# A change to a kernel

A Trainium2 kernel in Tile for eight cores. Each change is traced through the code before it is run; then its result is given, and at the end why.

## The inputs

From the reference program:

~~~python
kernel_name = 'mk_seq_preln_d1_jaxref_r8_60cff7'
_drawn_inputs = setup_float32
def setup_float32(seed: int=0):
    np.random.seed(seed)
    _w = jnp.asarray
    def _L0_attn_setup():
        import jax, jax.numpy as jnp
        import numpy as np
        D_MODEL, D_STATE, BATCH, SEQ_LEN = (128, 64, 4, 512)
        key = jax.random.key(0)
        k1, k2, k3, k4 = jax.random.split(key, 4)
        x = jax.random.normal(k1, (BATCH, SEQ_LEN, D_MODEL), dtype=jnp.float32)
        A = jax.random.normal(k2, (D_STATE, D_STATE), dtype=jnp.float32) * 0.01
        B = jax.random.normal(k3, (D_STATE, D_MODEL), dtype=jnp.float32) * 0.01
        C = jax.random.normal(k4, (D_MODEL, D_STATE), dtype=jnp.float32) * 0.01
        D = jnp.ones((D_MODEL,), dtype=jnp.float32)
        return {'x': x, 'A': A, 'B': B, 'C': C, 'D': D}
    _L0_attn_in = _L0_attn_setup()
    def _L0_ffn_setup():
        import jax, jax.numpy as jnp
        import numpy as np
        B, S, H, F, E = (1, 256, 128, 256, 8)
        def _swiglu(x, wg, wu, wd):
            return jax.nn.silu(x @ wg.T) * (x @ wu.T) @ wd.T
        key = jax.random.key(0)
        ks = jax.random.split(key, 8)
        sc = 1.0 / np.sqrt(H)
        scf = 1.0 / np.sqrt(F)
        return {'hidden_states': jax.random.normal(ks[0], (B, S, H), jnp.float32), 'gate_w': jax.random.normal(ks[1], (E, H), jnp.float32) * sc, 'shared_gate': jax.random.normal(ks[2], (F, H), jnp.float32) * sc, 'shared_up': jax.random.normal(ks[3], (F, H), jnp.float32) * sc, 'shared_down': jax.random.normal(ks[4], (H, F), jnp.float32) * scf, 'r_gate': jax.random.normal(ks[5], (E, F, H), jnp.float32) * sc, 'r_up': jax.random.normal(ks[6], (E, F, H), jnp.float32) * sc, 'r_down': jax.random.normal(ks[7], (E, H, F), jnp.float32) * scf}
    _L0_ffn_in = _L0_ffn_setup()
    _d = {'L0_attn_x': _L0_attn_in['x'], 'L0_attn_A': _L0_attn_in['A'], 'L0_attn_B': _L0_attn_in['B'], 'L0_attn_C': _L0_attn_in['C'], 'L0_attn_D': _L0_attn_in['D'], 'L0_ffn_gate_w': _L0_ffn_in['gate_w'], 'L0_ffn_shared_gate': _L0_ffn_in['shared_gate'], 'L0_ffn_shared_up': _L0_ffn_in['shared_up'], 'L0_ffn_shared_down': _L0_ffn_in['shared_down'], 'L0_ffn_r_gate': _L0_ffn_in['r_gate'], 'L0_ffn_r_up': _L0_ffn_in['r_up'], 'L0_ffn_r_down': _L0_ffn_in['r_down']}
    _x0 = _d['L0_attn_x']
    _d['L0_attn_x'] = jax.random.normal(jax.random.fold_in(jax.random.key(0), 1), (16, 512, 128), dtype=_x0.dtype)
    del _x0
    return _d
def setup_float32(seed=0):
    import zlib
    import numpy as np
    out = dict(_drawn_inputs(seed))
    spreads = {'L0_attn_D': (1.0, 0.2)}
    factors = {'L0_attn_A': 35.827, 'L0_attn_B': 4.788, 'L0_attn_C': 4.686}
    for name, (base, spread) in spreads.items():
        noise = np.random.default_rng([zlib.crc32(name.encode()), seed]).standard_normal(out[name].shape)
        drawn = base * np.exp(spread * noise) if base else spread * noise
        out[name] = jnp.asarray(drawn.astype(out[name].dtype))
    for name, factor in factors.items():
        out[name] = (out[name] * factor).astype(out[name].dtype)
    return out
def setup_inputs():
    return {k: jnp.asarray(v).astype(jnp.bfloat16) for k, v in setup_float32(0).items()}
~~~

## The kernel

This version passes the check below.

~~~python
from concourse import bass, mybir
from concourse.libnrt import (
    PhysicalAddress,
    get_dma_mask_from_physical,
    logical_to_physical_core_id,
)
BF = mybir.dt.bfloat16
F16 = mybir.dt.float16
F32 = mybir.dt.float32
I32 = mybir.dt.int32
AF = mybir.ActivationFunctionType
OP = mybir.AluOpType
AX = mybir.AxisListType
ET = mybir.EngineType
NE = 8
CAP = 64
CORES = 8
SHIFT = 319
BIG = 2048
def input_shard_spec():
    eight = ("core_a", "core_b", "hbm")
    four = ("core_b", "hbm")
    return {"L0_attn_x": (eight, None, None)} | {
        n: (four, None, None) for n in ("L0_ffn_r_gate", "L0_ffn_r_up", "L0_ffn_r_down")}
def phys_of(lg, node):
    return logical_to_physical_core_id(lg % 128, node, trn_type="TRN2")
def die_of(arm):
    rank = arm.logical % CORES
    base = arm.logical - rank
    first = rank - rank % 4
    return rank, base, first, [phys_of(base + first + i, arm.node_id_4) for i in range(4)]
def sent_by(arm):
    return sum(bin(get_dma_mask_from_physical(arm.pa.phys, to)).count("1") for to in die_of(arm)[3])
def kernel(tc, ins, outs):
    nc = tc.nc
    V, S, G, T, Y = nc.vector, nc.scalar, nc.gpsimd, nc.tensor, nc.sync
    x_in = ins["L0_attn_x"]
    out = outs[0]
    with (
        tc.sbuf_pool(name="sb", bufs=1) as sb,
        tc.tile_pool(name="psf", bufs=6, space=bass.MemoryType.PSUM) as psf,
        tc.tile_pool(name="psx", bufs=1, space=bass.MemoryType.PSUM) as psx,
        tc.sbuf_pool(name="rot", bufs=3) as rot,
    ):
        def st(name, shape, dt=BF):
            return sb.tile(shape, dt, name=name, tag=name)
        cnt = [0]
        def ps(dt=F32):
            cnt[0] += 1
            t = psf.tile([128, 512], F32, name=f"ps{cnt[0]}", tag="t")
            return t[:] if dt == F32 else t[:].bitcast(dt)
        x_sb = st("x_sb", [128, 2, 2, 2, 128])
        epst = st("epst", [128, 1], F32)
        G.memset(epst[:], 1e-5)
        warm = st("warm", [128, 1], F32)
        for k, q in ((0, Y), (1, S)):
            q.dma_start(
                out=x_sb[:, k].rearrange("p s j d -> p s (j d)"),
                in_=x_in[:, k * 256:(k + 1) * 256, :].rearrange("s (p j) d -> p s (j d)", j=2),
            )
        S.activation(warm[:], epst[:], AF.Sqrt, bias=epst[:], scale=1.0)
        own = st("own", [128, 2, 3, 256])
        for i, nm in enumerate(("L0_ffn_r_gate", "L0_ffn_r_up")):
            Y.dma_start(out=own[:, :, i], in_=ins[nm][:, :, :].rearrange("e (p j) h -> p e (j h)", j=2))
        Y.dma_start(out=own[:, :, 2], in_=ins["L0_ffn_r_down"][:, :, :].rearrange("e h f -> h e f"))
        Bn = st("Bn", [64, 128])
        Y.dma_start(out=Bn[:], in_=ins["L0_attn_B"][:, :])
        A = ins["L0_attn_A"]
        acol = st("acol", [128, 1])
        Y.dma_start(out=acol[:], in_=bass.AP(getattr(A, "tensor", A), 0, [[0, 2], [65, 64], [1, 1]]))
        Dcol = st("Dcol", [128, 1])
        Y.dma_start(out=Dcol[:], in_=ins["L0_attn_D"][:].rearrange("(p o) -> p o", o=1))
        C = ins["L0_attn_C"]
        Cn = st("Cn", [128, 128])
        Y.dma_start(out=Cn[:].rearrange("p (i c) -> p i c", i=2), in_=bass.AP(getattr(C, "tensor", C), 0, [[64, 128], [0, 2], [1, 64]]))
        gwn = st("gwn", [8, 128])
        Y.dma_start(out=gwn[:], in_=ins["L0_ffn_gate_w"][:, :])
        shr = st("shr", [128, 3, 256])
        for i, nm in enumerate(("L0_ffn_shared_gate", "L0_ffn_shared_up")):
            Y.dma_start(out=shr[:, i], in_=ins[nm][:, :].rearrange("(p j) h -> p (j h)", j=2))
        Y.dma_start(out=shr[:, 2], in_=ins["L0_ffn_shared_down"][:, :])
        mhalf = st("mhalf", [128, 4], F32)
        G.memset(mhalf[:], -0.5)
        ones = st("ones", [128, 128])
        G.memset(ones[:], 1.0)
        onesh = st("onesh", [128, 128], F16)
        G.memset(onesh[:], 1.0)
        CTb = st("CTb", [128, 2, 128])
        identb = st("identb", [128, 128], BF)
        G.affine_select(identb[:], ones[:], [[-1, 128]], OP.is_equal, 0.0, base=0, channel_multiplier=1)
        identh = st("identh", [128, 128], F16)
        G.affine_select(identh[:], onesh[:], [[-1, 128]], OP.is_equal, 0.0, base=0, channel_multiplier=1)
        us = st("us", [128, 128])
        w1 = st("w1", [128, 128])
        eoff = st("eoff", [128, 2, 8])
        ei = st("ei", [128, 2, 8], I32)
        iota = st("iota", [128, 8, CAP], F16)
        iota2 = st("iota2", [128, 8, CAP], F16)
        ioi = st("ioi", [128, 8, CAP], I32)
        npi = st("npi", [128, 1], I32)
        npm = st("npm", [128, 1], F32)
        def consts_late():
            G.memset(CTb[:], 0.0)
            G.affine_select(us[:], ones[:], [[1, 128]], OP.is_gt, 0.0, base=0, channel_multiplier=-1)
            G.affine_select(w1[:], us[:], [[-1, 128]], OP.not_equal, -float(BIG), base=0, channel_multiplier=1)
            G.iota(ei[:], [[0, 2], [256, 8]], base=0, channel_multiplier=0)
            G.tensor_copy(eoff[:], ei[:])
            G.iota(ioi[:], [[256, 8], [1, CAP]], base=-BIG, channel_multiplier=0)
            G.tensor_copy(iota[:], ioi[:])
            G.iota(npi[:], [[0, 1]], base=SHIFT, channel_multiplier=-1)
            G.tensor_copy(npm[:], npi[:])
            G.tensor_scalar(npm[64:128], npm[64:128], float(CAP - 256), None, OP.add)
        class LN:
            def __init__(self, nm, n, src, dst):
                self.n, self.src, self.dst = n, src, dst
                self.stt = st(nm + "st", [128, n, 6], F32)
                self.mv = st(nm + "mv", [128, n, 2], F32)
                self.std = st(nm + "std", [128, n], F32)
                self.rstd = st(nm + "rstd", [128, n], F32)
                self.nb = st(nm + "nb", [128, n], F32)
            def stats(self, *js):
                for j in js:
                    V.bn_stats(self.stt[:, j], self.src(j))
            def aggr(self):
                for j in range(self.n):
                    V.bn_aggr(self.mv[:, j], self.stt[:, j])
            def sqrt(self):
                S.activation(self.std[:], self.mv[:, :, 1], AF.Sqrt, bias=epst[:], scale=1.0)
            def recip(self, nb=True):
                V.reciprocal(self.rstd[:], self.std[:])
                if nb:
                    V.scalar_tensor_tensor(self.nb[:], self.mv[:, :, 0], -1.0, self.rstd[:], OP.mult, OP.mult)
            def rsqrt_pool(self):
                G.tensor_scalar(self.std[:], self.mv[:, :, 1], 1e-5, None, OP.add)
                G.tensor_tensor(self.rstd[:], self.std[:], mhalf[:, 0:self.n], OP.pow)
            def nbias_pool(self):
                G.tensor_tensor(self.nb[:], self.mv[:, :, 0], self.rstd[:], OP.mult)
                G.tensor_scalar(self.nb[:], self.nb[:], -1.0, None, OP.mult)
            def nbias(self):
                V.scalar_tensor_tensor(self.nb[:], self.mv[:, :, 0], -1.0, self.rstd[:], OP.mult, OP.mult)
            def apply(self, j, e):
                if e is S:
                    S.activation(self.dst(j), self.src(j), AF.Identity, bias=self.nb[:, j:j + 1], scale=self.rstd[:, j:j + 1])
                else:
                    e.tensor_scalar(self.dst(j), self.src(j), self.mv[:, j, 0:1], self.rstd[:, j:j + 1], OP.subtract, OP.mult)
        xn = st("xn", [128, 2, 4, 128])
        xnT = st("xnT", [128, 2, 2, 256])
        hT = st("hT", [128, 512])
        smallT = st("smallT", [128, 72])
        diagD = st("diagD", [128, 128])
        BT, gwT = smallT[:, 0:64], smallT[:, 64:72]
        X1 = [psx.tile([128, 512], F32, name=f"X1{s}", tag=f"X1{s}") for s in range(2)]
        x2n = st("x2n", [128, 2, 4, 128])
        x2nT = st("x2nT", [128, 2, 512])
        mine = [st(f"mine{i}", [128, 768]) for i in range(2)]
        Wsh = st("Wsh", [128, 768])
        WG = [st(f"WG{i}", [128, 4, 512]) for i in range(2)]
        WD = [st(f"WD{i}", [128, 4, 256]) for i in range(2)]
        def wgu(e, i, b):
            o = i * 256 + b * 128
            return Wsh[:, o:o + 128] if e == 8 else WG[e % 2][:, e // 2, o:o + 128]
        def wdn(e, b):
            o = b * 128
            return Wsh[:, 512 + o:640 + o] if e == 8 else WD[e % 2][:, e // 2, o:o + 128]
        Dc32 = st("Dc32", [128, 1], F32)
        def x1blk(k, m):
            return X1[k][:, m * 128:(m + 1) * 128]
        stp = {}
        def small_b():
            stp[0] = ps(BF)
            T.transpose(stp[0][:, 0:64], Bn[:], identb[0:64, 0:64])
        def small_b_ev():
            S.copy(BT, stp[0][:, 0:64])
        def small_d():
            G.tensor_copy(Dc32[:], Dcol[:])
            G.tensor_scalar(diagD[:], identb[:], Dc32[:, 0:1], None, OP.mult)
        def small_c():
            stp[1] = ps(BF)
            T.transpose(stp[1][:, 0:128], Cn[:], identb[:])
            T.transpose(stp[1][:, 128:136], gwn[:], identb[0:8, 0:8])
        def small_c_ev():
            S.copy(CTb[0:64, 0], stp[1][0:64, 0:128])
            S.copy(CTb[64:128, 1], stp[1][64:128, 0:128])
            S.copy(gwT, stp[1][:, 128:136])
        def x1_init(k):
            T.matmul(X1[k][:], identb[:], x_sb[:, k].rearrange("p s j d -> p (s j d)"), start=True, stop=False,
                     skip_group_check=True)
        xtp = {}
        def xn_T(k, s):
            tp = xtp[k, s] = ps(BF)
            for j in range(2):
                T.transpose(tp[:, j * 128:(j + 1) * 128], xn[:, k, 2 * s + j], identb[:])
        def xn_ev(k, s, e):
            (S.copy if e is S else V.tensor_copy)(xnT[:, k, s].rearrange("d (p j) -> d j p", j=2),
                                                  xtp[k, s][:, 0:256].rearrange("d (j p) -> d j p", j=2))
        bus = {}
        def bu(k):
            b = bus[k] = ps()
            for s in range(2):
                T.matmul(b[64 * s:64 * s + 64, 0:256], BT, xnT[:, k, s], start=True, stop=True)
        def scan(k, lo=0, hi=256):
            c = k * 256 + lo
            V.tensor_tensor_scan(hT[:, c:k * 256 + hi], acol[:, 0:1].to_broadcast([128, hi - lo]), bus[k][:, lo:hi],
                                 0.0 if c == 0 else hT[:, c - 1:c], OP.mult, OP.add)
        def dmm(k):
            for m in range(4):
                T.matmul(x1blk(k, m), xnT[:, k, m // 2].rearrange("d (p j) -> d j p", j=2)[:, m % 2], diagD[:],
                         start=False, stop=False, skip_group_check=True)
        def cmm(k):
            for j in range(2):
                T.matmul(X1[k][:].rearrange("p (s j d) -> p j s d", s=2, j=2)[:, j],
                         hT[:, k * 256:(k + 1) * 256].rearrange("c (p j) -> c j p", j=2)[:, j],
                         CTb[:], start=False, stop=False, skip_group_check=True)
        hots = st("hots", [128, 4, 2, 8])
        class R:
            def __init__(self, q):
                self.q, self.k, self.s = q, q // 2, q % 2
                self.slh = st(f"slh{q}", [128, 2], F16)
                self.slot = st(f"slot{q}", [128, 2], F32)
                self.sc = st(f"sc{q}", [128, 2], F32)
                self.oh = hots[:, q]
                self.mx = st(f"mx{q}", [128, 2], F32)
                self.th = st(f"th{q}", [128, 2], F32)
                self.srow = st(f"srow{q}", [128, 256], F16)
                self.P = st(f"P{q}", [128, 2, 8 * CAP])
                self.PT = st(f"PT{q}", [128, 4, 256])
        def x2_T(r):
            r.bank = ps()
            for j in range(2):
                T.transpose(r.bank.bitcast(BF)[:, j * 128:(j + 1) * 128], x2n[:, r.k, 2 * r.s + j], identb[:])
        def x2_ev(r, e=S):
            (S.copy if e is S else V.tensor_copy)(x2nT[:, r.k, r.s * 256:(r.s + 1) * 256], r.bank.bitcast(BF)[:, 0:256])
        def logits(r):
            for j in range(2):
                o = r.s * 256 + j * 128
                T.matmul(r.bank[:, 128 + j * 8:136 + j * 8], x2nT[:, r.k, o:o + 128], gwT, start=True, stop=True,
                         skip_group_check=True)
        def top(r):
            V.tensor_reduce(r.mx[:], r.bank[:, 128:144].rearrange("p (j e) -> p j e", j=2), AX.X, OP.max)
        def hot(r):
            V.tensor_tensor(r.oh, r.bank[:, 128:144].rearrange("p (j e) -> p j e", j=2),
                            r.mx[:].unsqueeze(2).to_broadcast([128, 2, 8]), OP.is_equal)
        def score(r):
            S.activation(r.th[:], r.mx[:], AF.Tanh, scale=0.5)
        def cums(r):
            r.cum = r.bank[:, 144:160].rearrange("p (j e) -> p j e", j=2)
            T.matmul(r.cum, identb[:], eoff[:], start=True, stop=False, skip_group_check=True)
            T.matmul(r.cum, w1[:], r.oh, start=False, stop=False, skip_group_check=True)
            T.matmul(r.cum[:, 1], ones[:], r.oh[:, 0], start=False, stop=True, skip_group_check=True)
        def slots(r):
            V.tensor_reduce(r.slot[:], r.cum, AX.X, OP.min)
        def slots_h(r, e):
            e.tensor_copy(r.slh[:], r.slot[:])
        def scores(r, e):
            e.tensor_scalar(r.sc[:], r.th[:], 0.5, 0.5, OP.mult, OP.add)
        full = st("full", [1, 1], I32)
        cnb = {}
        def counts():
            cnb[0] = ps()
            for j in range(2):
                T.matmul(cnb[0][0:1, 0:32], ones[:, 0:1], hots[:, :, j], start=(j == 0), stop=(j == 1), skip_group_check=True)
        def flag():
            V.tensor_reduce(full[:], cnb[0][0:1, 0:32], AX.X, OP.max)
        over = {}
        def load_flag():
            over["n"] = nc.values_load(full[0:1, 0:1], engines=[ET.PE, ET.DVE, ET.Activation, ET.Pool, ET.SP], min_val=0,
                                       max_val=256)
        def mkP(r, j, e=V, dst=None, iota=iota):
            e.tensor_scalar((dst or r.P)[:, j], iota[:].rearrange("p e r -> p (e r)"), r.slot[:, j:j + 1], r.sc[:, j:j + 1],
                            OP.is_equal, OP.mult)
        def srows(r, bank=None):
            r.srp = bank or ps()
            for j in range(2):
                T.matmul(r.srp[:, j * 128:(j + 1) * 128], r.slh[:, j:j + 1].to_broadcast([128, 128]), identh[:],
                         start=True, stop=True)
        def srow_ev(r):
            S.activation(r.srow[:], r.srp[:, 0:256], AF.Identity, bias=npm[:], scale=1.0)
        def mkPT(r, c, e=V, dst=None):
            e.tensor_scalar((dst or r.PT)[:, c], r.srow[:], float(512 * c - BIG + SHIFT), None, OP.is_equal)
        def idle(n):
            tp = ps()
            for _ in range(n):
                T.matmul(tp[:, 0:128], ones[:], ones[:], start=True, stop=True)
        wtp = {}
        def w_T(src, w):
            tp = wtp[w] = ps(BF)
            for i in range(2):
                for j in range(2):
                    o = i * 256 + j * 128
                    T.transpose(tp[:, o:o + 128], src[:, i, j * 128:(j + 1) * 128], identb[:])
            for j in range(2):
                o = 512 + j * 128
                T.transpose(tp[:, o:o + 128], src[:, 2].rearrange("d (q j) -> d j q", j=2)[:, j], identb[:])
        def w_ev(w, dst, lo, hi, e=S):
            (S.copy if e is S else V.tensor_copy)(dst[:, lo:hi], wtp[w][:, lo:hi])
        def share(W, lo, sem):
            for arm in tc.SwitchCoreId([ET.Pool], n=512):
                rank, base, first, peers = die_of(arm)
                for i in range(2):
                    for n in (1, 2, 3, 0):
                        to = peers[(rank + n) % 4]
                        pa = PhysicalAddress.from_phys(to)
                        cc.remote_dma(W[i][:, rank - first], mine[i][:, lo:lo + W[i].shape[2]], remote_sem=cc.sems[sem],
                                      pid=pa.pnc, routing_id=pa.rid, local_sem=cc.sems[6],
                                      dma_engine_mask=get_dma_mask_from_physical(arm.pa.phys, to))
                cc.wait_inc(cc.sems[sem], 2 * sent_by(arm), acquire=[w[:] for w in W])
        recv = [st(f"recv{q}", [128, 8, 256]) for q in range(4)]
        class F:
            o, bank, bank2, bank3, part = "", None, None, None, 4
            def __init__(self, q):
                self.q, self.k, self.s = q, q // 2, q % 2
                self.gu, self.rg, self.ra, self.yps = {}, {}, {}, {}
                self.P, self.PT = r[q].P, r[q].PT
        def gather(f, j):
            if j == 0:
                f.gp = f.bank or ps()
            T.matmul(f.gp, x2n[:, f.k, f.s * 2 + j], f.P[:, j], start=(j == 0), stop=(j == 1))
        def gather_ev(f):
            f.xs = rot.tile([128, 8 * CAP], BF, name=f"xs{f.q}", tag="xs" + f.o, bufs=4)
            S.copy(f.xs[:], f.gp)
        def sh_mm(f):
            f.sp = [ps(), ps()]
            for i in range(2):
                for b in range(2):
                    T.matmul(f.sp[i][:, b * 256:(b + 1) * 256], wgu(8, i, b),
                             x2nT[:, f.k, f.s * 256:(f.s + 1) * 256], start=True, stop=True)
        def sh_silu(f):
            f.sg = rot.tile([128, 512], BF, name=f"sg{f.q}", tag="sg", bufs=2)
            S.activation(f.sg[:], f.sp[0], AF.Silu)
        def sh_mul(f):
            f.sa = rot.tile([128, 512], BF, name=f"sa{f.q}", tag="sa", bufs=2)
            V.tensor_tensor(f.sa[:], f.sg[:], f.sp[1], OP.mult)
        def sh_dn(f):
            for j in range(2):
                for b in range(2):
                    T.matmul(x1blk(f.k, f.s * 2 + j), f.sa[:, b * 256 + j * 128:b * 256 + (j + 1) * 128], wdn(8, b),
                             start=False, stop=False, skip_group_check=True)
        def gu_mm(f, h, i):
            f.gu[h, i] = (f.bank if i == 0 else f.bank3) or ps()
            for e4 in range(4):
                e = 4 * h + e4
                for b in range(2):
                    o = (e4 * 2 + b) * CAP
                    T.matmul(f.gu[h, i][:, o:o + CAP], wgu(e, i, b), f.xs[:, e * CAP:(e + 1) * CAP], start=True, stop=True)
        def silu_table():
            S.activation(warm[:], epst[:], AF.Silu)
        def gu_silu(f, h):
            f.rg[h] = rot.tile([128, 512], BF, name=f"rg{f.q}{h}", tag="rg" + f.o, bufs=16)
            S.activation(f.rg[h][:], f.gu[h, 0], AF.Silu)
        def gu_mul(f, h):
            f.ra[h] = rot.tile([128, 512], BF, name=f"ra{f.q}{h}", tag="ra" + f.o, bufs=16)
            V.tensor_tensor(f.ra[h][:], f.rg[h][:], f.gu[h, 1], OP.mult)
        def dn_mm(f, h):
            if h == 0 or f.part == 2:
                f.yp = f.bank2 or ps()
            for c in (2 * h, 2 * h + 1):
                for b in range(2):
                    for e2 in range(2):
                        o = ((c % 2 * 2 + e2) * 2 + b) * CAP
                        T.matmul(f.yp[64 * e2:64 * e2 + 64, c * 128:(c + 1) * 128], f.ra[h][:, o:o + CAP],
                                 wdn(2 * c + e2, b), start=(b == 0), stop=(b == 1), skip_group_check=True)
            f.yps[2 * h // f.part] = f.yp
        def y_ev(f, h=0):
            if h == 0:
                f.y = rot.tile([128, 512], BF, name=f"y{f.q}", tag="y" + f.o, bufs=4)
            lo, hi = h * f.part * 128, (h + 1) * f.part * 128
            S.copy(f.y[:, lo:hi], f.yps[h][:, lo:hi])
        def ungather(f, h=0):
            for c in range(h * f.part, (h + 1) * f.part):
                for j in range(2):
                    T.matmul(x1blk(f.k, f.s * 2 + j), f.PT[:, c, j * 128:(j + 1) * 128], f.y[:, c * 128:(c + 1) * 128],
                             start=False, stop=(c == 3), skip_group_check=True)
        def fin(f):
            S.copy(recv[f.q][:, 0], X1[f.k][:, f.s * 256:(f.s + 1) * 256])
        def overflow():
            banks = ps(), ps(), ps()
            V.tensor_copy(iota2[:], iota[:])
            with tc.For_i(0, 256 // CAP - 1, 1):
                V.tensor_scalar(iota2[:], iota2[:], float(CAP), None, OP.add)
                for q in range(4):
                    V.tensor_scalar(r[q].srow[:], r[q].srow[:], -float(CAP), None, OP.add)
                    f = F(q)
                    f.o, f.q = "o", f"o{q}"
                    f.bank, f.bank2, f.bank3 = banks
                    f.P = rot.tile([128, 2, 8 * CAP], BF, name=f"Po{q}", tag="Po", bufs=1)
                    f.PT = rot.tile([128, 4, 256], BF, name=f"PTo{q}", tag="PTo", bufs=1)
                    for j in range(2):
                        mkP(r[q], j, V, f.P, iota2)
                    for c in range(4):
                        mkPT(r[q], c, V, f.PT)
                    for j in range(2):
                        gather(f, j)
                    gather_ev(f)
                    for h in range(2):
                        for i in range(2):
                            gu_mm(f, h, i)
                        gu_silu(f, h)
                        gu_mul(f, h)
                        dn_mm(f, h)
                    y_ev(f)
                    ungather(f)
        l1 = [LN(f"l1{k}", 4, lambda m, k=k: x_sb[:, k, m // 2, m % 2], lambda m, k=k: xn[:, k, m]) for k in range(2)]
        l2 = [LN(f"l2{q}", 2, lambda j, q=q: x1blk(q // 2, q % 2 * 2 + j), lambda j, q=q: x2n[:, q // 2, q % 2 * 2 + j])
              for q in range(4)]
        r = [R(q) for q in range(4)]
        f = [F(q) for q in range(4)]
        f[3].part = 2
        with tc.collective(replica_groups=[list(range(8))], shared_outs=[r[:] for r in recv] + [w[:] for w in WG + WD], sems=8) as cc:
            with tc.manual_schedule(engines={ET.PE, ET.DVE, ET.Activation, ET.Pool}):
                idle(12)
                consts_late()
                x1_init(0)
                l1[0].stats(0, 1, 2, 3)
                x1_init(1)
                l1[0].aggr()
                l1[1].stats(0, 1)
                w_T(own[:, 0], 0)
                l1[0].sqrt()
                l1[0].recip(False)
                l1[1].stats(2, 3)
                small_b()
                w_T(own[:, 1], 1)
                l1[0].nbias()
                l1[0].apply(1, V)
                small_b_ev()
                l1[0].apply(3, S)
                l1[0].apply(0, V)
                small_d()
                l1[0].apply(2, V)
                w_ev(0, mine[0], 0, 512, S)
                xn_T(0, 0)
                l1[1].aggr()
                xn_T(0, 1)
                xn_ev(0, 0, V)
                l1[1].sqrt()
                small_c()
                idle(5)
                w_ev(1, mine[1], 512, 768, V)
                xn_ev(0, 1, S)
                small_c_ev()
                l1[1].recip(False)
                w_ev(0, mine[0], 512, 768, V)
                bu(0)
                l1[1].apply(3, G)
                l1[1].nbias()
                dmm(0)
                l1[1].apply(1, V)
                l1[1].apply(0, S)
                scan(0)
                idle(2)
                l1[1].apply(2, S)
                xn_T(1, 0)
                w_ev(1, mine[1], 0, 512, S)
                cmm(0)
                xn_ev(1, 0, V)
                xn_T(1, 1)
                w_T(shr, 2)
                l2[0].stats(0, 1)
                xn_ev(1, 1, S)
                share(WG, 0, 4)
                l2[0].aggr()
                w_ev(2, Wsh, 0, 512, S)
                l2[1].stats(0, 1)
                bu(1)
                share(WD, 512, 5)
                dmm(1)
                l2[1].aggr()
                l2[0].sqrt()
                scan(1, 0, 128)
                idle(11)
                silu_table()
                l2[1].rsqrt_pool()
                l2[0].recip(False)
                scan(1, 128, 256)
                l2[0].apply(1, V)
                cmm(1)
                l2[0].apply(0, V)
                idle(3)
                l2[2].stats(0, 1)
                w_ev(2, Wsh, 512, 768, S)
                l2[1].nbias_pool()
                x2_T(r[0])
                idle(7)
                l2[2].aggr()
                x2_ev(r[0], S)
                l2[1].apply(1, V)
                l2[2].rsqrt_pool()
                l2[3].stats(0, 1)
                logits(r[0])
                l2[1].apply(0, S)
                sh_mm(f[0])
                top(r[0])
                l2[0].nbias()
                hot(r[0])
                score(r[0])
                x2_T(r[1])
                l2[3].aggr()
                cums(r[0])
                scores(r[0], V)
                idle(4)
                x2_ev(r[1], S)
                slots(r[0])
                l2[2].nbias_pool()
                sh_silu(f[0])
                mkP(r[0], 0, V)
                sh_mm(f[1])
                slots_h(r[0], G)
                mkP(r[0], 1, V)
                l2[2].apply(1, S)
                l2[3].rsqrt_pool()
                gather(f[0], 0)
                sh_mul(f[0])
                sh_silu(f[1])
                logits(r[1])
                gather(f[0], 1)
                top(r[1])
                l2[2].apply(0, V)
                gather_ev(f[0])
                srows(r[0])
                sh_dn(f[0])
                hot(r[1])
                sh_mul(f[1])
                l2[3].nbias_pool()
                x2_T(r[2])
                srow_ev(r[0])
                cums(r[1])
                gu_mm(f[0], 1, 0)
                x2_ev(r[2], S)
                l2[3].apply(1, V)
                gu_mm(f[0], 0, 0)
                mkPT(r[0], 2, G)
                score(r[1])
                gu_silu(f[0], 1)
                mkPT(r[0], 0, V)
                logits(r[2])
                scores(r[1], V)
                gu_mm(f[0], 1, 1)
                slots(r[1])
                top(r[2])
                gu_mm(f[0], 0, 1)
                slots_h(r[1], V)
                gu_silu(f[0], 0)
                hot(r[2])
                mkPT(r[0], 3, G)
                gu_mul(f[0], 1)
                srows(r[1])
                cums(r[2])
                l2[3].apply(0, S)
                sh_dn(f[1])
                gu_mul(f[0], 0)
                sh_mm(f[2])
                score(r[2])
                srow_ev(r[1])
                mkPT(r[0], 1, G)
                x2_T(r[3])
                slots(r[2])
                mkPT(r[1], 0, V)
                sh_silu(f[2])
                dn_mm(f[0], 0)
                slots_h(r[2], V)
                scores(r[2], V)
                mkPT(r[1], 2, V)
                mkPT(r[1], 1, G)
                mkP(r[2], 0, V)
                dn_mm(f[0], 1)
                x2_ev(r[3], S)
                mkP(r[2], 1, V)
                srows(r[2])
                y_ev(f[0])
                logits(r[3])
                mkP(r[1], 0, V)
                gather(f[2], 0)
                mkPT(r[1], 3, G)
                gather(f[2], 1)
                top(r[3])
                srow_ev(r[2])
                mkP(r[1], 1, V)
                ungather(f[0])
                score(r[3])
                hot(r[3])
                gather_ev(f[2])
                mkPT(r[2], 2, V)
                mkPT(r[2], 3, V)
                cums(r[3])
                mkPT(r[2], 0, V)
                gather(f[1], 0)
                mkPT(r[2], 1, V)
                fin(f[0])
                sh_mul(f[2])
                gu_mm(f[2], 1, 0)
                gu_mm(f[2], 1, 1)
                gu_silu(f[2], 1)
                scores(r[3], V)
                gather(f[1], 1)
                slots(r[3])
                slots_h(r[3], V)
                sh_dn(f[2])
                mkP(r[3], 1, V)
                gather_ev(f[1])
                gu_mm(f[2], 0, 0)
                gu_mul(f[2], 1)
                gu_mm(f[2], 0, 1)
                gu_silu(f[2], 0)
                counts()
                gu_mm(f[1], 0, 0)
                mkP(r[3], 0, V)
                gu_mm(f[1], 0, 1)
                flag()
                gu_silu(f[1], 0)
                gu_mul(f[2], 0)
                gu_mm(f[1], 1, 0)
                gu_mm(f[1], 1, 1)
                gu_silu(f[1], 1)
                gather(f[3], 0)
                gu_mul(f[1], 0)
                gather(f[3], 1)
                dn_mm(f[2], 0)
                gu_mul(f[1], 1)
                gather_ev(f[3])
                dn_mm(f[2], 1)
                dn_mm(f[1], 0)
                y_ev(f[2])
                dn_mm(f[1], 1)
                gu_mm(f[3], 0, 0)
                y_ev(f[1])
                ungather(f[2])
                gu_silu(f[3], 0)
                gu_mm(f[3], 1, 0)
                fin(f[2])
                gu_mm(f[3], 0, 1)
                gu_silu(f[3], 1)
                ungather(f[1])
                gu_mul(f[3], 0)
                gu_mm(f[3], 1, 1)
                fin(f[1])
                srows(r[3])
                sh_mm(f[3])
                gu_mul(f[3], 1)
                srow_ev(r[3])
                dn_mm(f[3], 0)
                mkPT(r[3], 3, V)
                sh_silu(f[3])
                mkPT(r[3], 1, V)
                dn_mm(f[3], 1)
                mkPT(r[3], 2, V)
                mkPT(r[3], 0, V)
                y_ev(f[3], 0)
                sh_mul(f[3])
                y_ev(f[3], 1)
                ungather(f[3], 0)
                ungather(f[3], 1)
                sh_dn(f[3])
                fin(f[3])
            def deliver():
                for arm in tc.SwitchCoreId([ET.Pool, ET.SP], n=512):
                    rank = arm.logical % CORES
                    base = arm.logical - rank
                    node = arm.node_id_4
                    dst = phys_of(base, node)
                    cc.wait_inc(cc.sems[6], 4 * sent_by(arm), acquire_for_writing=[m[:] for m in mine], block_collective=True)
                    if rank:
                        pa = PhysicalAddress.from_phys(dst)
                        mask = get_dma_mask_from_physical(arm.pa.phys, dst)
                        for q in (0, 2, 1, 3):
                            cc.remote_dma(recv[q][:, rank], recv[q][:, 0], remote_sem=cc.sems[7 if q == 3 and rank > 3 else q],
                                          pid=pa.pnc, routing_id=pa.rid, dma_engine_mask=mask)
                    else:
                        lanes = [0] + [bin(get_dma_mask_from_physical(phys_of(base + c, node), dst)).count("1")
                                       for c in range(1, CORES)]
                        ov = out[:, :, :].rearrange("(r s) (k p j) d -> k s p r (j d)", s=2, k=2, j=2)
                        with tc.manual_schedule(engines={ET.SP}):
                            for q in (0, 2, 1, 3):
                                for lo, hi in [(0, 1), (1, 4), (4, 8)] if q == 3 else [(0, 8)]:
                                    if hi > 1:
                                        far = q == 3 and lo == 4
                                        cc.wait_inc(cc.sems[7 if far else q], sum(lanes[lo:hi]), acquire=[recv[q][:, max(lo, 1):hi]])
                                    Y.dma_start(out=ov[q // 2, q % 2][:, lo:hi], in_=recv[q][:, lo:hi])
            load_flag()
            with tc.If(over["n"] > CAP) as more:
                overflow()
                for q in range(4):
                    S.copy(recv[q][:, 0], X1[q // 2][:, q % 2 * 256:(q % 2 + 1) * 256])
                deliver()
            with more.Else():
                deliver()
~~~

## The check

Each version is built for the chip and then run in the instruction-level simulator with its race detector on. The run must end, and the outputs must be finite and agree with the reference within bounds. A version can fail by a data race, a semaphore race, a deadlock, NaN or inf, wrong values, a read of memory that it has not written, or a refusal by the build. The simulator fills memory that was never written with NaN and refuses most reads of bytes that still belong to an earlier tile. Tile gives a tile its slot at its first write; tiles of one tag take their slots in the order in which the code first writes them, while other ready work may be reordered; a deadlock over slots is found when the kernel is built.

## Change 1, to the kernel above

~~~diff
--- before.py
+++ after.py
@@ -669,11 +669,12 @@
                                        for c in range(1, CORES)]
                         ov = out[:, :, :].rearrange("(r s) (k p j) d -> k s p r (j d)", s=2, k=2, j=2)
                         with tc.manual_schedule(engines={ET.SP}):
-                            for q in (0, 2, 1, 3):
-                                for lo, hi in [(0, 1), (1, 4), (4, 8)] if q == 3 else [(0, 8)]:
-                                    if hi > 1:
-                                        far = q == 3 and lo == 4
-                                        cc.wait_inc(cc.sems[7 if far else q], sum(lanes[lo:hi]), acquire=[recv[q][:, max(lo, 1):hi]])
+                            for q, cuts in zip((0, 2, 1, 3), ((0, 2, 4, 8), (0, 4, 8), (0, 4, 8), (0, 1, 4, 8))):
+                                if q < 3:
+                                    cc.wait_inc(cc.sems[q], sum(lanes), acquire=[recv[q][:, 1:]])
+                                for lo, hi in zip(cuts, cuts[1:]):
+                                    if q == 3 and lo:
+                                        cc.wait_inc(cc.sems[7 if lo == 4 else q], sum(lanes[lo:hi]), acquire=[recv[q][:, lo:hi]])
                                     Y.dma_start(out=ov[q // 2, q % 2][:, lo:hi], in_=recv[q][:, lo:hi])
             load_flag()
             with tc.If(over["n"] > CAP) as more:
~~~

### Trace

1. The diff has one hunk, inside `deliver()`, in the rank 0 arm, under `tc.manual_schedule(engines={ET.SP})`.
 - The q order stays 0, 2, 1, 3, now zipped with cut tuples.
 - For q < 3, one `cc.wait_inc(cc.sems[q], sum(lanes), acquire=[recv[q][:, 1:]])` now stands ahead of an inner loop. The single store over 0:8 becomes three stores (q=0) or two (q=2, q=1).
 - For q = 3 the wait is conditional on `lo` and uses sems[7] when `lo == 4`.
 - It touches recv[0..3], `out`, and sems 0, 1, 2, 3 and 7. No tile, tag or PSUM bank is added.

2. The loop by hand.
 - q=0, cuts (0,2,4,8): wait on sems[0], stores 0:2, 2:4, 4:8.
 - q=2, cuts (0,4,8): wait on sems[2], stores 0:4, 4:8.
 - q=1, cuts (0,4,8): wait on sems[1], stores 0:4, 4:8.
 - q=3, cuts (0,1,4,8): store 0:1 with no wait; wait on sems[3], store 1:4; wait on sems[7], store 4:8.
 Both outer tuples have four entries, so `zip` drops nothing. Every q covers slots 0 to 7 exactly once.

3. Do the wait values still match the increments? `lanes = [0] + [...]` holds eight entries and lanes[0] is 0. So `sum(lanes)` equals the old `sum(lanes[0:8])`, the mask bits of ranks 1 to 7. Each sender does one `cc.remote_dma(recv[q][:, rank], recv[q][:, 0], remote_sem=...)` per q. For q=3, ranks 1–3 raise sems[3] and ranks 4–7 raise sems[7], matching sum(lanes[1:4]) and sum(lanes[4:8]). Each semaphore is waited on once in this arm, with the full total of its senders, so no subset of increments can meet it.

4. Could a store read a remote slot before its data lands? For q=0, the store of 0:2 reads slot 1 from rank 1, and 2:4 reads slots 2 and 3. The wait comes before all three stores and acquires `recv[q][:, 1:]`, slots 1 to 7, the same range as the old `max(lo, 1):hi` with lo=0, hi=8. Had the wait stayed inside with a partial sum for 0:2, another rank's increments could have met it; here the total is required first. For q=3, 0:1 reads only the local slot, and slots 1:4 and 4:8 are acquired by their own waits. The split stores stay behind complete arrivals.

5. What of slot 0? `fin(f)` writes `recv[f.q][:, 0]` on ScalarE, or the `S.copy` in the overflow branch does. The first store of each q includes slot 0, under the same tile name, so its dependency on that write is tracked as before. The later pieces start at 2 or 4 and need nothing from ScalarE.

6. Are the new access patterns legal? `ov` is `k s p r (j d)`. With k and s fixed, `[:, lo:hi]` gives [128, hi-lo, 256], the shape of `recv[q][:, lo:hi]`. In `out`, an r step is two sequences, and (j d) is 256 contiguous bf16, 512 bytes, because j is the row's neighbour. Partitions lie in dim 0 on the SBUF side, and dtypes match, so SP can issue the copies. Each moves at most 128×4 runs of data, far from the 65,535 descriptors per engine that the Trainium skill's DMA page gives as the limit. `1:` is an ordinary open slice of a dimension of 8.

7. Can the pieces collide in DRAM? Cuts are disjoint in r, and different q write different (k, s). The DMA page says that two DMAs on one queue are not ordered, but no store here reads or rewrites another's bytes. An ordering edge added between them could only delay them.

8. Stores in the arm go from 6 to 3+2+2+3 = 10. Does that exceed anything? Completion tracking has eight hardware DMA processors, so the arm can now reuse one of them. The opening sequence already issues 1+1 loads of x plus 2+1+1+1+1+1+1+2+1 = 11 more through hardware queues, 13 in all, so reuse occurs before the arm. The new feature is reuse inside one conditional arm; those semaphores are generated, and the printed lines show no manual count that depends on six stores.

9. Could a new wait cycle arise? Ranks 1 to 7 send without waiting for rank 0's stores. Rank 0's SP waits keep the order sems 0, 2, 1, 3, 7. No remote write depends on any split store, so there is no cycle. Both the `If` and `Else` arms call the same `deliver()`, and only one executes.

10. The riskiest new access is the store of `recv[0][:, 0:2]`, which mixes the local slot with rank 1's. It is closed by the preceding wait on sems[0] for `sum(lanes)` acquiring `recv[q][:, 1:]`, with slot 0 tracked from `fin`. The remaining doubt is the larger DMA count inside the arm. A correct run is the forecast.

Verdict before the run: it passes the check (chance of passing: 93 in 100).

### Result

The version passed the check.

## Why change 1 passed

A near version read memory that it had not written, or went out of bounds:

~~~text
concourse.bass_interp.WorkerFailure: Worker process crashed during simulation: 1 (exit code 1)
Worker 1 raised RuntimeError: Attempt to read data for sbuf tensor recv0_170 (id: 48) accessed memory that's partially uninitialized
~~~

From that version to this one:

~~~diff
--- before.py
+++ after.py
@@ -671,8 +671,9 @@
                         with tc.manual_schedule(engines={ET.SP}):
                             for q, cuts in zip((0, 2, 1, 3), ((0, 2, 4, 8), (0, 4, 8), (0, 4, 8), (0, 1, 4, 8))):
+                                if q < 3:
+                                    cc.wait_inc(cc.sems[q], sum(lanes), acquire=[recv[q][:, 1:]])
                                 for lo, hi in zip(cuts, cuts[1:]):
-                                    if hi > 1:
-                                        far = q == 3 and lo == 4
-                                        cc.wait_inc(cc.sems[7 if far else q], sum(lanes[lo:hi]), acquire=[recv[q][:, max(lo, 1):hi]])
+                                    if q == 3 and lo:
+                                        cc.wait_inc(cc.sems[7 if lo == 4 else q], sum(lanes[lo:hi]), acquire=[recv[q][:, lo:hi]])
                                     Y.dma_start(out=ov[q // 2, q % 2][:, lo:hi], in_=recv[q][:, lo:hi])
             load_flag()
~~~

The riskiest spot is q=0, whose single store became three (0:2, 2:4, 4:8) while ranks 1 to 7 all raise one semaphore, `cc.sems[0]`. A count on that semaphore does not say which rank's data landed. `cc.wait_inc`, without `block_collective=True`, holds no engine; it makes later reads of the buffers in `acquire=` wait for the announced count. Here `cc.wait_inc(cc.sems[q], sum(lanes), acquire=[recv[q][:, 1:]])` stands ahead of the inner loop, so every piece reading a remote slot waits for all seven senders' increments.

The near version announced only `sum(lanes[lo:hi])` per piece. For 0:2 that is `lanes[1]`, with `recv[q][:, 1:2]` acquired, so any sender's increments could meet it before rank 1's write arrived. The error names `recv0_170` as partially uninitialized. The piece is not named, but the 0:2 or 2:4 store is the likely reader, since the wait before 4:8 brings the announced total to the full sum.

q=3 may still wait per piece: ranks 1 to 3 raise `cc.sems[3]`, the others `cc.sems[7]`, and cuts 1:4 and 4:8 follow those groups exactly. The rule comes from the code and how `wait_inc` counts; the message agrees.

The trace in hindsight. The forecast was right, and steps 3 and 4 decided it: each wait demands the full total of its semaphore's senders, and step 4 even named the near version's fault, "another rank's increments could have met it". Step 5 is false where it says "The later pieces start at 2 or 4": for q=3 one starts at 1, by cuts (0,1,4,8). Its conclusion about slot 0 stands. The other numbers recount correctly: 10 stores against 6, and 13 opening loads. The simulator pass settles step 8's doubt about more DMAs in one arm, for the checker; no chip run is given.

To carry over. When a store of remotely written slots is cut into pieces, check that each piece waits for the full total of every sender on its semaphore, or that the semaphore is raised only by the senders of that piece and the piece waits for the full total of those senders.
